# A change to a kernel

A Trainium2 kernel in raw Bass. Each change is traced through the code before it is run; then its result is given, and at the end why.

## The inputs

From the reference program:

~~~python
kernel_name = 'mk_macaron_d1_jaxref_r4_c7fbf4'
~~~

The reference program's inputs, by name, type and shape:

~~~text
L0_attn_hidden_states: float32 [8, 512, 256]
L0_attn_Wq: float32 [256, 256]
L0_attn_bq: float32 [256]
L0_attn_Wk: float32 [256, 256]
L0_attn_bk: float32 [256]
L0_attn_Wv: float32 [256, 256]
L0_attn_bv: float32 [256]
L0_ffn_gamma1: float32 [256]
L0_ffn_Wq: float32 [256, 256]
L0_ffn_bq: float32 [256]
L0_ffn_Wdown: float32 [256, 64]
L0_ffn_bdown: float32 [64]
L0_ffn_Wup: float32 [64, 512]
L0_ffn_bup: float32 [512]
L0_ffn_Wo: float32 [256, 256]
L0_ffn_bo: float32 [256]
L0_ffn_gamma2: float32 [256]
L0_ffn_Wg: float32 [256, 8]
L0_ffn_bg: float32 [8]
L0_ffn_We: float32 [8, 256, 256]
~~~

## The kernel

This version passes the check below. Parts that the changes do not touch are left out, as marked.

~~~python
from contextlib import ExitStack
import concourse.bass as bass
from concourse import mybir
F32 = mybir.dt.float32
F32R = mybir.dt.float32r
ALU = mybir.AluOpType
ACT = mybir.ActivationFunctionType
AX = mybir.AxisListType
P = 128
# ... lines 10 to 17 stand in the diff
    while live:
        live.sort(key=lambda x: x[2] / x[1])
# ... lines 20 to 25 left out
def ffn_plan(B, NT, KC, with_weights):
    plan = []
    put = lambda *piece: plan.append(piece)
# ... lines 29 to 36 left out
    def front(s):
# ... lines 38 to 42 left out
        for p in range(NT // 2):
            put("q", s, p)
            yield
            put("kv", s, p)
            yield
# ... lines 48 to 59 stand in the diff
                put("turn_probs", c - 1)
# ... lines 61 to 71 stand in the diff
            yield
        for k in range(KC):
            put("oT", s, k)
# ... lines 75 to 82 left out
        yield
        for k in range(KC):
# ... lines 85 to 92 stand in the diff
    def experts(s):
        for i in range(NT):
# ... lines 95 to 102 left out
    for step in range(B + 3):
# ... lines 104 to 113 left out
    plan = []
    put = lambda *piece: plan.append(piece)
# ... lines 116 to 156 left out
class Chain:
    def __init__(self, sem):
        self.sem, self.n = sem, 0
    def step(self, ins):
        self.n += 1
        ins.then_inc(self.sem, 1)
def macaron(nc, a, out):
    x_dram = a["L0_attn_hidden_states"]
    B, S, D = x_dram.shape
    NT = S // P
    KC = D // P
    L = a["L0_ffn_Wdown"].shape[1]
    E = a["L0_ffn_We"].shape[0]
# ... lines 170 to 181 stand in the diff
            return ctx.enter_context(nc.semaphore(name))
        def sbt(scope, name, shape, dt=F32):
            return scope.enter_context(nc.sbuf_tensor(name, shape, dt))
# ... lines 185 to 191 stand in the diff
        ones2 = sbt(ctx, "ones2", [P, P], F32R)
        wq = sbt(ctx, "wq", [P, 2, KC, D], F32R)
        wo = sbt(ctx, "wo", [P, 2, KC, D], F32R)
# ... lines 195 to 210 stand in the diff
        dve_own, act_own, pool_own = (Chain(sem(n)) for n in ("dve_own", "act_own", "pool_own"))
        s_const, s_pad, s_consts_dve, s_hi, s_lo = (sem(n) for n in ("s_const", "s_pad", "s_consts_dve", "s_hi", "s_lo"))
# ... lines 213 to 215 left out
        s_q, s_q_turned, s_kv, s_kv_turned = (sem(n) for n in ("s_q", "s_q_turned", "s_kv", "s_kv_turned"))
        s_kvx = {w: sem("s_kvx" + w) for w in "VPA"}
        (s_score, s_sub, s_exp, s_rc, s_pT, s_at, s_attend, s_on) = (
            sem(n) for n in ("s_score", "s_sub", "s_exp", "s_rc", "s_pT", "s_at", "s_attend", "s_on"))
# ... lines 220 to 227 stand in the diff
                             "a_vm", "a_v"))
        (a_score, a_max, a_shift, a_exp, a_total, a_inv, a_norm, a_values, a_ct, a_ctT, a_add) = (
            sem(n) for n in ("a_score", "a_max", "a_shift", "a_exp", "a_total", "a_inv", "a_norm",
                             "a_values", "a_ct", "a_ctT", "a_add"))
        def product(e, out_ap, terms, opened=False):
# ... lines 233 to 240 stand in the diff
        def ffn(tag):
            phase = 0 if tag == "a" else 1
            k0 = phase * B
            plan = ffn_plan(B, NT, KC, phase == 0)
            with ExitStack() as scope:
                def sb(name, shape, dt=F32):
                    return sbt(scope, f"{name}{tag}", shape, dt)
                raw = sb("bn_raw", [P, NT, 6])
                mv = [sb(f"mv{n}", [P, NT, 2]) for n in range(4)]
                rs = [sb(f"rs{n}", [P, 4, NT]) for n in range(4)]
# ... lines 251 to 265 stand in the diff
                xs2 = sb("xs2", [P, NT, D])
# ... lines 267 to 280 stand in the diff
                for n in (KC * 2 * L, KC * D, KC * D, 2 * D, NB):
                    ends.append(ends[-1] + n)
                raw_d = stage[:, ends[0]:ends[1]].rearrange("p (k r l) -> p k r l", k=KC, r=2)
# ... lines 284 to 286 left out
                raw_g = sb("raw_g", [P, KC, E])[:, :, :]
                raw_b = stage[0:2, ends[4]:ends[5]]
                bhi = h2[1][0:2, :, :, :].rearrange("p x k t -> p (x k t)").bitcast(F32)[:, 0:NB]
# ... lines 290 to 296 stand in the diff
                        return s_la_lo, job
                    if name == "q":
                        return s_q_turned, k + piece[2] + 1
                    if name == "kv":
                        return s_kv_turned, k + piece[2] + 1
                    if name == "scores":
                        return s_sub, c
                    if name == "turn_probs":
                        return s_at, c
# ... lines 306 to 327 stand in the diff
                        k = k0 + s
# ... lines 329 to 331 left out
                        if name == "hT":
                            kk = piece[2]
# ... lines 334 to 339 left out
                        elif name == "down":
# ... lines 341 to 343 left out
                            terms = [(wd[:, y_, kk, :], hT[:, x_, kk, :]) for kk in range(KC) for x_, y_ in THREE]
                            product(e, psum[:, b, :], terms).then_inc(s_down, 1)
                        elif name == "q":
                            p = piece[2]
# ... lines 348 to 354 stand in the diff
                        elif name == "kv":
                            p = piece[2]
                            if k == 0 and p == 0:
                                e.wait_ge(s_lo, 4)
# ... lines 359 to 402 stand in the diff
                                pr = 2 * s + i // 2
                                e.wait_ge(s_ot, 2 * k0 + pr + 1)
                                ins = e.transpose(psum[:, b, i * P:(i + 1) * P], ot[pr % 2][:, i % 2, kk * P:(kk + 1) * P],
                                                  ident[:, :])
                            ins.then_inc(s_oT, 1)
                        elif name == "wo":
                            p = piece[2]
# ... lines 410 to 416 stand in the diff
                        elif name == "h2T":
                            kk = piece[2]
                            e.wait_ge(s_xs2, k + 1)
                            for i in range(NT):
                                ins = e.transpose(psum[:, b, i * P:(i + 1) * P], xs2[:, i, kk * P:(kk + 1) * P], ident[:, :])
                            ins.then_inc(s_h2T, 1)
                        elif name == "gate":
# ... lines 424 to 441 stand in the diff
                                if (n - 3) % 2 == 0:
                                    e.wait_ge(s_ev, 4 * (ug // 4) + (ug % 4) // 2 * 2 + 2)
# ... lines 444 to 449 stand in the diff
                        e.wait_ge(load, count)
                        e.wait_ge(s_hi, hi)
# ... lines 452 to 459 stand in the diff
                    for piece in plan:
                        name, s = piece[0], piece[1] if len(piece) > 1 else 0
                        k = k0 + s
# ... lines 463 to 496 left out
                        elif name == "weights_early":
# ... lines 498 to 504 left out
                            e.tensor_tensor(bias[0:2, :], raw_b, bhi, ALU.subtract).then_inc(s_lo, 1)
                            split_lo(wu[:, 1], raw_u, wu[:, 0], l_wu, 32, 4)
                        elif name == "weights_late":
                            split_lo(wo[:, 1], raw_o, wo[:, 0], l_wo, 16, 5)
# ... lines 509 to 516 stand in the diff
                            e.scalar_tensor_tensor(out=hT[:, 1, kk, :], in0=psum[:, b, :], scalar=gam[:, 0, kk:kk + 1],
                                                   in1=hT[:, 0, kk, :].bitcast(F32), op0=ALU.mult,
                                                   op1=ALU.subtract).then_inc(s_hT_lo, 1)
                        elif name == "down":
                            up = slice(L, 2 * L)
                            e.wait_ge(s_la_hi, k + 1)
                            e.scalar_tensor_tensor(out=la[up, :], in0=psum[up, b, :], scalar=bdn[up, 0:1],
                                                   in1=la[up, :].bitcast(F32), op0=ALU.add, op1=ALU.subtract).then_inc(s_la_lo, 1)
                        elif name == "q":
# ... lines 526 to 542 stand in the diff
                                        kv[:, 0].rearrange("p b g d -> p g b d"))
                            e.transpose(kvc[n][:, :, 1, :].rearrange("p r h -> p h r"),
                                        kv[:, 1].rearrange("p b g d -> p d b g")).then_inc(s_kv_turned, 1)
# ... lines 546 to 582 stand in the diff
                            e.wait_ge(s_oT_hi, 2 * k + kk + 1)
                            e.tensor_tensor(oT[:, 1, kk, :], psum[:, b, :], oT[:, 0, kk, :].bitcast(F32),
                                            ALU.subtract).then_inc(s_oT_lo, 1)
# ... lines 586 to 591 left out
                        elif name == "half":
# ... lines 593 to 597 left out
                            e.scalar_tensor_tensor(out=xv, in0=x1[:, :, :].rearrange("p i d -> p (i d)"), scalar=0.5,
                                                   in1=xv, op0=ALU.mult, op1=ALU.add).then_inc(s_xh, 1)
                        elif name == "h2T":
                            kk = piece[2]
                            h = h2[s % 2]
                            e.wait_ge(s_h2_hi, 2 * k + kk + 1)
# ... lines 604 to 612 stand in the diff
                                            ALU.subtract).then_inc(s_gsub, 1)
                        elif name == "gate_softmax":
                            g = gate[s % 2]
                            e.wait_ge(s_gexp, k + 1)
# ... lines 617 to 626 left out
                        elif name == "expert" and piece[3] % 2 == 0:
# ... lines 628 to 631 left out
                            for w in range(2):
# ... lines 633 to 636 left out
                                e.scalar_tensor_tensor(out=xi, in0=psum[:, u % 3, w * D:(w + 1) * D],
# ... lines 638 to 658 stand in the diff
                    def split_hi(dst, src, load, count):
                        e.wait_ge(load, count)
                        e.activation(dst, src, ACT.Copy).then_inc(s_hi, 1)
                    if phase == 0:
                        e.preload_act_table_set("natural_log_exp_and_others")
                    for piece in plan:
                        name, s = piece[0], piece[1] if len(piece) > 1 else 0
                        k = k0 + s
                        b = bank_of.get(piece)
# ... lines 668 to 681 stand in the diff
                                e.wait_ge(l_gam1, 16)
                            if s:
                                e.wait_ge(s_kv, 2 * k)
                            e.wait_ge(s_hT, 2 * k + kk + 1)
                            e.activation(hT[:, 0, kk, :], psum[:, b, :], ACT.Copy, scale=gam[:, 0, kk:kk + 1]).then_inc(s_hT_hi, 1)
                        elif name == "down":
# ... lines 688 to 692 left out
                            e.activation(la[:, :], psum[:, b, :], ACT.Identity, bias=bdn[:, 0:1]).then_inc(s_la_hi, 1)
# ... lines 694 to 709 stand in the diff
                            if s:
                                e.wait_ge(s_wo, 2 * k)
                            e.wait_ge(s_oT, 2 * k + kk + 1)
                            e.activation(oT[:, 0, kk, :], psum[:, b, :], ACT.Copy).then_inc(s_oT_hi, 1)
# ... lines 714 to 726 left out
                        elif name == "h2T":
                            kk = piece[2]
                            if k == 0 and kk == 0:
                                e.wait_ge(l_gam2, 16)
                            if s >= 2:
                                e.wait_ge(s_em, 16 * (k - 1))
                            elif phase == 0:
                                e.wait_ge(s_lo, 3)
# ... lines 735 to 747 stand in the diff
                        elif name == "expert" and piece[3] % 2 == 1:
# ... lines 749 to 757 left out
                def pool_program(e):
                    own = pool_own
                    if phase == 0:
# ... lines 761 to 764 left out
                        own.step(e.memset(half_neg[:, :], -0.5))
                        e.memset(ones2f[:, :], 1.0).then_inc(s_const, 1)
# ... lines 767 to 775 stand in the diff
                        r, nm = rs[s % 4], negm[s % 4]
# ... lines 777 to 793 left out
                            expand(e, s, "P", lambda o, src, m_: e.tensor_scalar(o, src, m_, 1.0, ALU.mult, ALU.mult))
# ... lines 795 to 818 left out
                def sp_program(e):
                    if phase == 0:
# ... lines 821 to 826 left out
                        for r in range(2):
# ... lines 828 to 838 stand in the diff
                        e.dma_start(raw_o, a["L0_ffn_Wo"].rearrange("(k c) n -> c k n", c=P)).then_inc(l_wo, 16)
# ... lines 840 to 853 stand in the diff
                            e.dma_start(out[b].rearrange("(p i) d -> p i d", i=NT), X[:, b, :, :]).then_inc(s_out, 16)
                        e.wait_ge(s_out, 16 * B)
# ... lines 856 to 871 left out
        def attention():
# ... lines 873 to 876 left out
            with ExitStack() as scope:
                def sb(name, shape, dt=F32):
                    return sbt(scope, f"{name}_s", shape, dt)
# ... lines 880 to 885 left out
                hT = sb("hT", [P, 2, KC, S], F32R)
# ... lines 887 to 922 left out
                def pe_program(e):
                    for piece in plan:
                        name, bk = piece[0], bank_of.get(piece)
# ... lines 926 to 933 left out
                        elif name == "qk":
# ... lines 935 to 939 left out
                            terms = [(aw[w][:, y_, k, hg * P:(hg + 1) * P], hT[:, x_, k, :]) for k in range(KC) for x_, y_ in THREE]
                            product(e, psum[:, bk, :], terms).then_inc(a_qk, 1)
                        elif name == "v":
# ... lines 943 to 949 stand in the diff
                        elif name == "score":
                            u, half = piece[1:]
# ... lines 952 to 959 left out
                            for hg in range(NHG):
                                for j in (2 * half, 2 * half + 1):
                                    rows = slice(j * GD, (j + 1) * GD)
# ... lines 963 to 967 left out
                        elif name == "shift":
                            u, half = piece[1:]
# ... lines 970 to 1168 left out
    shape = arrays["in_L0_attn_hidden_states"].shape
# ... lines 1170 to 1173 left out
~~~

## The check

Each version is built for the chip and then run in the instruction-level simulator with its race detector on. The run must end, and the outputs must be finite and agree with the reference within bounds. A version can fail by a data race, a semaphore race, a deadlock, NaN or inf, wrong values, a read of memory that it has not written, or a refusal by the build. The simulator fills memory that was never written with NaN and refuses most reads of bytes that still belong to an earlier tile.

## Change 1, to the kernel above

~~~diff
--- before.py
+++ after.py
@@ -10,8 +10,8 @@
 BANK = 512
 LN_EPS = 1e-5
 RMS_EPS = 1e-6
-W_BACK, W_TOK, W_FRONT = 10, 22, 11
-EXPAND = "VPVAVPAA"
+W_BACK, W_TOK, W_FRONT = 9, 10, 11
+EXPAND = "VPAAVPAV"
 THREE = ((0, 0), (1, 0), (0, 1))
 def interleave(*lists):
     live = [[g, n, 0] for g, n in lists if g is not None]
@@ -48,12 +48,12 @@
         if s + 1 < B:
             yield from norm(s + 1)
     def tokens(s):
-        for c in range(4 * s, 4 * s + 4 if s < B else 4 * s + 1):
+        for c in range(2 * s, 2 * s + 2 if s < B else 2 * s + 1):
             if c == 0:
                 put("expand", 0)
-            if c < 4 * B:
+            if c < 2 * B:
                 put("scores", c)
-                if c == 0:
+                if c == 0 and with_weights:
                     put("split_experts")
                 yield
             if c:
@@ -61,11 +61,11 @@
                 yield
                 put("attend", c - 1)
             yield
-            if c + 1 < 4 * B:
+            if c + 1 < 2 * B:
                 put("expand", c + 1)
             yield
-            if c and c % 2 == 0:
-                put("turn_out", c // 2 - 1)
+            if c:
+                put("turn_out", c - 1)
             yield
     def back(s):
         while ("turn_out", 2 * s + 1) not in plan:
@@ -85,8 +85,6 @@
             put("h2T", s, k)
             yield
         put("gate", s)
-        yield
-        put("gateT", s)
         yield
         put("gate_softmax", s)
         yield
@@ -170,12 +168,13 @@
     H, HD = 16, D // 16
     G = 8
     GD = D // G
-    T8 = P // HD
+    T4 = P // HD // 2
     NR = 32
-    CR = NR // 2
+    HALF = P // 2
+    WIN = 3 * H
     HQ = P // GD
     NHG = G // HQ
-    assert S == BANK and KC == 2 and 2 * L == P and T8 == 8 and HD == 16 and HQ == 4
+    assert S == BANK and KC == 2 and 2 * L == P and T4 == 4 and HD == 16 and HQ == 4
     ctx = ExitStack()
     with ctx:
         def sem(name):
@@ -185,7 +184,8 @@
         psum = ctx.enter_context(nc.psum_tensor("psum", [P, 8, BANK], F32))
         X = sbt(ctx, "X", [P, B, NT, D])
         ident = sbt(ctx, "ident", [P, P])
-        mask8 = sbt(ctx, "mask8", [P, T8])
+        mask8 = sbt(ctx, "mask8", [P, 2 * T4])
+        mask4 = sbt(ctx, "mask4", [P, T4])
         half_neg = sbt(ctx, "half_neg", [P, 8])
         row1 = sbt(ctx, "row1", [2, 1])
         ones2f = sbt(ctx, "ones2f", [2, P])
@@ -195,16 +195,16 @@
         wd = sbt(ctx, "wd", [P, 2, KC, 2 * L], F32R)
         wu = sbt(ctx, "wu", [P, 2, 2 * D], F32R)
         wg = sbt(ctx, "wg", [P, 2, KC, E], F32R)
-        NB = 4 * BANK
-        BQ, BU, BO, BV = 0, BANK, 2 * BANK, 3 * BANK
+        we = sbt(ctx, "we", [P, 2, KC, E, D], F32R)
+        BQ, BU, BO, BV, BG = (0, D), (D, 2 * D), (3 * D, D), (4 * D, D), (5 * D, E)
+        NB = 5 * D + E
         bias = sbt(ctx, "bias", [P, NB], F32R)
         gam = sbt(ctx, "gam", [P, 2, KC])
         bdn = sbt(ctx, "bdn", [P, 1])
-        bgate = sbt(ctx, "bgate", [E, 1])
         abq = sbt(ctx, "abq", [P, 2, KC])
         l_x = [sem(f"l_x{b}") for b in range(B)]
         l_wd, l_gam1, l_bdn, l_wq, l_bias, l_wu = (sem("l_" + n) for n in ("wd", "gam1", "bdn", "wq", "bias", "wu"))
-        l_wo, l_wg, l_gam2, l_bgate, l_abq = (sem("l_" + n) for n in ("wo", "wg", "gam2", "bgate", "abq"))
+        l_wo, l_wg, l_gam2, l_abq = (sem("l_" + n) for n in ("wo", "wg", "gam2", "abq"))
         l_we = [sem(f"l_we{k}") for k in range(KC)]
         l_aw = [sem(f"l_aw{n}") for n in range(3)]
         s_out = sem("s_out")
@@ -220,8 +220,8 @@
         s_onT, s_ot = sem("s_onT"), sem("s_ot")
         (s_oT, s_oT_hi, s_oT_lo, s_x1p, s_wo, s_x1, s_sq, s_ms, s_rms2, s_xh, s_xs2) = (
             sem(n) for n in ("s_oT", "s_oT_hi", "s_oT_lo", "s_x1p", "s_wo", "s_x1", "s_sq", "s_ms", "s_rms2", "s_xh", "s_xs2"))
-        (s_h2T, s_h2_hi, s_h2_lo, s_gl, s_gT, s_gTT, s_gsub, s_gexp, s_gate) = (
-            sem(n) for n in ("s_h2T", "s_h2_hi", "s_h2_lo", "s_gl", "s_gT", "s_gTT", "s_gsub", "s_gexp", "s_gate"))
+        (s_h2T, s_h2_hi, s_h2_lo, s_gl, s_gsub, s_gexp, s_gate) = (
+            sem(n) for n in ("s_h2T", "s_h2_hi", "s_h2_lo", "s_gl", "s_gsub", "s_gexp", "s_gate"))
         s_em, s_ev, s_y, s_xi = (sem(n) for n in ("s_em", "s_ev", "s_y", "s_xi"))
         (a_stat, a_rstd, a_xs, a_hT, a_hT_hi, a_hT_lo, a_qk, a_part, a_vm, a_v) = (
             sem(n) for n in ("a_stat", "a_rstd", "a_xs", "a_hT", "a_hT_hi", "a_hT_lo", "a_qk", "a_part",
@@ -233,8 +233,10 @@
             for n, (l, r) in enumerate(terms):
                 ins = e.matmul(out_ap, l, r, start=(n == 0 and not opened), stop=(n == len(terms) - 1), skip_group_check=opened)
             return ins
-        def open_with_bias(e, bank, at):
-            e.matmul(psum[:, bank, :], ones2[:, :], bias[:, at:at + BANK], start=True, stop=False, skip_group_check=True)
+        def open_with_bias(e, bank, at, times):
+            lo, n = at
+            e.matmul(psum[:, bank, 0:times * n].rearrange("p (t n) -> p t n", t=times), ones2[:, :],
+                     bias[:, lo:lo + n].unsqueeze(1).to_broadcast([P, times, n]), start=True, stop=False, skip_group_check=True)
         def three(hl, i, w):
             cols = slice(i * P, (i + 1) * P)
             return [(hl[:, x, k, cols], w[:, y, k]) for k in range(KC) for x, y in THREE]
@@ -251,15 +253,15 @@
                 xs = sb("xs", [P, NT, D])
                 hT = sb("hT", [P, 2, KC, S], F32R)
                 la = sb("la", [P, S], F32R)
-                qc = [sb(f"qc{n}", [P, NR * H + H]) for n in range(3)]
+                qc = [sb(f"qc{n}", [P, NR // 2, WIN]) for n in range(3)]
                 kvc = [sb(f"kvc{n}", [P, NR, 2, HD]) for n in range(3)]
-                kvx = [sb(f"kvx{n}", [P, CR, 2, T8, HD]) for n in range(2)]
+                kvx = [sb(f"kvx{n}", [P, NR, 2, T4, HD]) for n in range(2)]
                 ex = [sb(f"ex{n}", [P, BANK]) for n in range(2)]
                 mx = [sb(f"mx{n}", [P, NR]) for n in range(2)]
                 sm = [sb(f"sm{n}", [P, NR]) for n in range(2)]
                 rc = [sb(f"rc{n}", [P, NR]) for n in range(3)]
-                at = [sb(f"at{n}", [P, CR * H + H]) for n in range(2)]
-                on = [sb(f"on{n}", [P, BANK]) for n in range(2)]
+                at = [sb(f"at{n}", [P, NR // 2, WIN]) for n in range(2)]
+                on = sb("on", [P, BANK])
                 ot = [sb(f"ot{n}", [P, 2, D]) for n in range(2)]
                 oT = sb("oT", [P, 2, KC, S], F32R)
                 x1 = sb("x1", [P, NT, D])
@@ -267,14 +269,12 @@
                 ssq = [sb(f"ssq{n}", [P, NT]) for n in range(2)]
                 rms = [sb(f"rms{n}", [P, NT]) for n in range(2)]
                 h2 = [sb(f"h2{n}", [P, 2, KC, S], F32R) for n in range(2)]
-                gT = sb("gT", [E, S])
                 gl = sb("gl", [P, NT, E])
                 gs = sb("gs", [P, 3, NT])
                 gate = [sb(f"gate{n}", [P, NT, E]) for n in range(2)]
                 y = sb("y", [P, 4, D])
-                we = sb("we", [P, 2, KC, E, D], F32R)
                 negm = [sb(f"negm{n}", [P, 2, NT]) for n in range(4)]
-                we_raw = [kvx[1][:, k * CR // KC:(k + 1) * CR // KC].rearrange("p r w t d -> p (r w t d)").rearrange(
+                we_raw = [kvx[1][:, k * NR // KC:(k + 1) * NR // KC].rearrange("p r w t d -> p (r w t d)").rearrange(
                     "p (e n) -> p e n", e=E) for k in range(KC)]
                 stage = kvx[0][:, :, :, :, :].rearrange("p r w t d -> p (r w t d)")
                 ends = [0]
@@ -290,7 +290,7 @@
                 def freed_by(piece):
                     name, n = piece[0], piece[1]
                     k, job = 2 * (k0 + n), k0 + n + 1
-                    c, pr = 4 * k0 + n + 1, 2 * k0 + n + 1
+                    c = 2 * k0 + n + 1
                     if name == "hT":
                         return s_hT_lo, k + piece[2] + 1
                     if name == "down":
@@ -306,22 +306,31 @@
                     if name == "attend":
                         return s_on, c
                     if name == "turn_out":
-                        return s_ot, pr
+                        return s_ot, c
                     if name == "oT":
                         return s_oT_lo, k + piece[2] + 1
                     if name == "wo":
                         return s_x1, k + piece[2] + 1
                     if name == "h2T":
                         return s_h2_lo, k + piece[2] + 1
-                    if name == "gate":
-                        return s_gT, job
                     return s_gsub, job
-                ring = [p for p in plan if p[0] in ("hT", "down", "q", "scores", "turn_probs", "attend", "oT", "wo", "h2T",
-                                                    "gate", "gateT")]
+                ring = [p for p in plan if p[0] in ("hT", "down", "q", "turn_probs", "turn_out", "oT", "wo", "h2T",
+                                                    "gate")]
                 bank_of = {p: 5 + (n + 1) % 3 for n, p in enumerate(ring)}
                 before = {p: freed_by(ring[n - 3]) for n, p in enumerate(ring) if n >= 3}
-                wide = [p for p in plan if p[0] in ("kv", "turn_out")]
+                wide = [p for p in plan if p[0] in ("kv", "scores", "attend")]
                 before |= {p: freed_by(wide[n - 1]) for n, p in enumerate(wide) if n >= 1}
+                def windows(e, left, right, w):
+                    for a4 in range(4):
+                        for half in range(2):
+                            for j in range(4):
+                                pi = 4 * a4 + j
+                                for u in range(2):
+                                    rows = slice(u * HALF, (u + 1) * HALF)
+                                    ins = e.matmul(psum[32 * j:32 * j + 32, 3 + u, a4 * HALF:(a4 + 1) * HALF],
+                                                   left[rows, pi, half * H:half * H + 2 * H], right[rows, 2 * pi + half, w, :, :],
+                                                   start=(half == 0), stop=(half == 1), skip_group_check=True)
+                    return ins
                 def pe_program(e):
                     for piece in plan:
                         name, s = piece[0], piece[1] if len(piece) > 1 else 0
@@ -348,7 +357,7 @@
                             if k == 0 and p == 0:
                                 e.wait_ge(s_consts_dve, 3)
                                 e.wait_ge(s_lo, 3)
-                            open_with_bias(e, b, BQ)
+                            open_with_bias(e, b, BQ, 2)
                             for i in (2 * p, 2 * p + 1):
                                 ins = product(e, psum[:, b, (i % 2) * D:(i % 2 + 1) * D], three(hT, i, wq), True)
                             ins.then_inc(s_q, 1)
@@ -359,44 +368,32 @@
                             e.wait_ge(s_la_lo, k + 1)
                             for i in (2 * p, 2 * p + 1):
                                 terms = [(la[:, i * P:(i + 1) * P], wu[:, y_, :]) for y_ in (0, 1)]
-                                open_with_bias(e, 3 + i % 2, BU)
+                                open_with_bias(e, 3 + i % 2, BU, 1)
                                 ins = product(e, psum[:, 3 + i % 2, :], terms, True)
                             ins.then_inc(s_kv, 1)
                         elif name == "scores":
-                            c, cg, pr, half = s, 4 * k0 + s, s // 2, s % 2
+                            c, cg = s, 2 * k0 + s
                             if c == 0:
                                 e.wait_ge(s_pad, 5 * (phase + 1))
                             for w in "VPA":
                                 e.wait_ge(s_kvx[w], cg + 1)
-                            q, kx = qc[pr % 3], kvx[c % 2]
-                            for r in range(CR):
-                                j, a4 = r % 4, r // 4
-                                at0 = (half * CR + r) * H
-                                ins = e.matmul(psum[32 * j:32 * j + 32, b, a4 * P:(a4 + 1) * P], q[:, at0:at0 + 32],
-                                               kx[:, r, 0, :, :], start=True, stop=True)
-                            ins.then_inc(s_score, 1)
+                            windows(e, qc[c % 3], kvx[c % 2], 0).then_inc(s_score, 1)
                         elif name == "turn_probs":
-                            c, cg = s, 4 * k0 + s
+                            c, cg = s, 2 * k0 + s
                             e.wait_ge(s_exp, cg + 1)
                             for a4 in range(4):
                                 ins = e.transpose(psum[:, b, a4 * P:(a4 + 1) * P], ex[c % 2][:, a4 * P:(a4 + 1) * P], ident[:, :])
                             ins.then_inc(s_pT, 1)
                         elif name == "attend":
-                            c, cg = s, 4 * k0 + s
+                            c, cg = s, 2 * k0 + s
                             e.wait_ge(s_at, cg + 1)
-                            for r in range(CR):
-                                j, a4 = r % 4, r // 4
-                                ins = e.matmul(psum[32 * j:32 * j + 32, b, a4 * P:(a4 + 1) * P],
-                                               at[c % 2][:, r * H:r * H + 32], kvx[c % 2][:, r, 1, :, :], start=True, stop=True)
-                            ins.then_inc(s_attend, 1)
+                            windows(e, at[c % 2], kvx[c % 2], 1).then_inc(s_attend, 1)
                         elif name == "turn_out":
-                            pr, prg = s, 2 * k0 + s
-                            for half in range(2):
-                                e.wait_ge(s_on, 2 * prg + half + 1)
-                                for a4 in range(4):
-                                    ins = e.transpose(psum[:, 3 + half, a4 * P:(a4 + 1) * P],
-                                                      on[half][:, a4 * P:(a4 + 1) * P], ident[:, :])
-                                ins.then_inc(s_onT, 1)
+                            c, cg = s, 2 * k0 + s
+                            e.wait_ge(s_on, cg + 1)
+                            for a4 in range(4):
+                                ins = e.transpose(psum[:, b, a4 * P:(a4 + 1) * P], on[:, a4 * P:(a4 + 1) * P], ident[:, :])
+                            ins.then_inc(s_onT, 1)
                         elif name == "oT":
                             kk = piece[2]
                             for i in range(NT):
@@ -410,7 +407,7 @@
                             if k == 0 and p == 0:
                                 e.wait_ge(s_lo, 5)
                             e.wait_ge(s_oT_lo, 2 * k + 2)
-                            open_with_bias(e, b, BO)
+                            open_with_bias(e, b, BO, 2)
                             for i in (2 * p, 2 * p + 1):
                                 ins = product(e, psum[:, b, (i % 2) * D:(i % 2 + 1) * D], three(oT, i, wo), True)
                             ins.then_inc(s_wo, 1)
@@ -424,18 +421,15 @@
                             if k == 0:
                                 e.wait_ge(s_lo, 6)
                             e.wait_ge(s_h2_lo, 2 * k + 2)
-                            terms = [(wg[:, y_, kk, :], h2[s % 2][:, x_, kk, :]) for kk in range(KC) for x_, y_ in THREE]
-                            product(e, psum[0:E, b, :], terms).then_inc(s_gl, 1)
-                        elif name == "gateT":
-                            e.wait_ge(s_gT, k + 1)
+                            open_with_bias(e, b, BG, NT)
                             for i in range(NT):
-                                ins = e.transpose(psum[:, b, i * E:(i + 1) * E], gT[:, i * P:(i + 1) * P], ident[0:E, 0:E])
-                            ins.then_inc(s_gTT, 1)
+                                ins = product(e, psum[:, b, i * E:(i + 1) * E], three(h2[s % 2], i, wg), True)
+                            ins.then_inc(s_gl, 1)
                         elif name == "expert":
                             i, n = piece[2], piece[3]
                             u = 16 * s + 4 * i + n
                             if s == 0 and i == 0 and n == 0:
-                                e.wait_ge(s_lo, 8 if phase == 0 else 13)
+                                e.wait_ge(s_lo, 8)
                             e.wait_ge(s_h2_lo, 2 * k + 2)
                             if u >= 3:
                                 ug = 16 * k0 + u - 3
@@ -444,6 +438,10 @@
                                 else:
                                     e.wait_ge(s_y, 4 * (ug // 4) + (ug % 4) // 2 * 2 + 2)
                             product(e, psum[:, u % 3, :], three(h2[s % 2], i, we[:, :, :, 2 * n:2 * n + 2, :])).then_inc(s_em, 1)
+                def by_half(t):
+                    return t[:, :].rearrange("p (a u t g) -> p a u t g", a=4, u=2, g=H)
+                def by_group(u):
+                    return psum[:, 3 + u, 0:BANK // 2].rearrange("p (a t g) -> p a t g", a=4, g=H)
                 def dve_program(e):
                     own = dve_own
                     def split_lo(dst_lo, src, dst_hi, load, count, hi):
@@ -452,8 +450,9 @@
                         e.tensor_tensor(dst_lo, src, dst_hi.bitcast(F32), ALU.subtract).then_inc(s_lo, 1)
                     if phase == 0:
                         e.wait_ge(s_const, 1)
-                        e.tensor_reduce(mask8[:, :], ident[:, :].rearrange("p (t c) -> p t c", t=T8), AX.X,
-                                        ALU.add).then_inc(s_consts_dve, 1)
+                        own.step(e.tensor_reduce(mask8[:, :], ident[:, :].rearrange("p (t c) -> p t c", c=HD), AX.X, ALU.add))
+                        e.wait_ge(own.sem, own.n)
+                        e.tensor_tensor(mask4[:, :], mask8[:, 0:T4], mask8[:, T4:], ALU.add).then_inc(s_consts_dve, 1)
                         e.tensor_copy(row1[:, :], ident[0:2, 1:2]).then_inc(s_consts_dve, 1)
                         e.wait_ge(s_const, 3)
                         e.tensor_copy(ones2[0:2, :], ones2f[:, :]).then_inc(s_consts_dve, 1)
@@ -509,8 +508,7 @@
                             split_lo(wg[:, 1], raw_g, wg[:, 0], l_wg, 16, 6)
                         elif name == "split_experts":
                             for kk in range(KC):
-                                split_lo(we[:, 1, kk], we_raw[kk], we[:, 0, kk], l_we[kk], 16 * (phase + 1),
-                                         (7 if phase == 0 else 12) + kk)
+                                split_lo(we[:, 1, kk], we_raw[kk], we[:, 0, kk], l_we[kk], 16, 7 + kk)
                         elif name == "hT":
                             kk = piece[2]
                             e.wait_ge(s_hT_hi, 2 * k + kk + 1)
@@ -526,17 +524,17 @@
                             p = piece[2]
                             n = (2 * s + p) % 3
                             if 2 * s + p >= 3:
-                                e.wait_ge(s_score, 2 * (2 * k + p - 3) + 2)
+                                e.wait_ge(s_score, 2 * k + p - 2)
                             e.wait_ge(s_q, 2 * k + p + 1)
                             src = psum[:, b, :].rearrange("p (b h d) -> p h b d", b=2, h=H)
-                            dst = qc[n][:, 0:NR * H].rearrange("p (r h) -> p h r", h=H)
-                            e.transpose(dst, src).then_inc(s_q_turned, 1)
+                            wide_q = qc[n][:, :, :].rearrange("p r (e h) -> p h r e", h=H)
+                            e.transpose(wide_q[:, :, :, 0:3:2], src).then_inc(s_q_turned, 1)
                         elif name == "kv":
                             p = piece[2]
                             n = (2 * s + p) % 3
                             if 2 * s + p >= 3:
                                 for w in "VPA":
-                                    e.wait_ge(s_kvx[w], 2 * (2 * k + p - 3) + 2)
+                                    e.wait_ge(s_kvx[w], 2 * k + p - 2)
                             e.wait_ge(s_kv, 2 * k + p + 1)
                             kv = psum[:, 3:5, :].rearrange("p b (g w d) -> p w b g d", w=2, d=HD)
                             e.transpose(kvc[n][:, :, 0, :].rearrange("p r h -> p h r"),
@@ -546,37 +544,43 @@
                         elif name == "expand":
                             expand(e, s, "V", lambda o, src, m_: e.tensor_scalar(o, src, m_, None, ALU.mult))
                         elif name == "scores":
-                            c, cg = s, 4 * k0 + s
+                            c, cg = s, 2 * k0 + s
                             e_, m_, s_, r_ = ex[c % 2], mx[c % 2], sm[c % 2], rc[c % 3]
-                            ps = psum[:, b, :].rearrange("p (t g) -> p t g", g=H)
-                            ev = e_[:, :].rearrange("p (t g) -> p t g", g=H)
+                            ps = psum[:, 3:5, 0:BANK // 2].rearrange("p u (t g) -> p u t g", g=H)
+                            mu = m_[:, :].rearrange("p (u t) -> p u t", u=2)
                             e.wait_ge(s_score, cg + 1)
-                            own.step(e.tensor_reduce(m_[:, :], ps, AX.X, ALU.max))
+                            own.step(e.tensor_reduce(mu, ps, AX.X, ALU.max))
                             if c >= 2:
                                 e.wait_ge(s_pT, cg - 1)
                             e.wait_ge(own.sem, own.n)
-                            e.tensor_tensor(ev, ps, m_[:, :].unsqueeze(2).to_broadcast([P, NR, H]), ALU.subtract).then_inc(s_sub, 1)
+                            for u in range(2):
+                                ins = e.tensor_tensor(by_half(e_)[:, :, u], by_group(u),
+                                                      mu[:, u].rearrange("p (a t) -> p a t", a=4).unsqueeze(3).to_broadcast(
+                                                          [P, 4, T4, H]), ALU.subtract)
+                            ins.then_inc(s_sub, 1)
                             e.wait_ge(s_exp, cg + 1)
-                            own.step(e.tensor_reduce(s_[:, :], ev, AX.X, ALU.add))
-                            e.wait_ge(own.sem, own.n)
-                            e.reciprocal(r_[:, :], s_[:, :]).then_inc(s_rc, 1)
+                            own.step(e.tensor_reduce(s_[:, :], e_[:, :].rearrange("p (t g) -> p t g", g=H), AX.X, ALU.add))
+                            e.wait_ge(own.sem, own.n)
+                            e.reciprocal(r_[:, :].rearrange("p (u a t) -> p a u t", u=2, a=4),
+                                         s_[:, :].rearrange("p (a u t) -> p a u t", u=2, a=4)).then_inc(s_rc, 1)
                         elif name == "attend":
-                            c, cg = s, 4 * k0 + s
-                            ps = psum[:, b, :].rearrange("p (t d) -> p t d", d=HD)
-                            ov = on[c % 2][:, :].rearrange("p (t d) -> p t d", d=HD)
-                            if c >= 2:
-                                e.wait_ge(s_onT, cg - 1)
+                            c, cg = s, 2 * k0 + s
+                            ru = rc[c % 3][:, :].rearrange("p (u a t) -> p u a t", u=2, a=4)
+                            if c:
+                                e.wait_ge(s_onT, cg)
                             e.wait_ge(s_rc, cg + 1)
                             e.wait_ge(s_attend, cg + 1)
-                            e.tensor_tensor(ov, ps, rc[c % 3][:, :].unsqueeze(2).to_broadcast([P, NR, HD]),
-                                            ALU.mult).then_inc(s_on, 1)
+                            for u in range(2):
+                                ins = e.tensor_tensor(by_half(on)[:, :, u], by_group(u),
+                                                      ru[:, u].unsqueeze(3).to_broadcast([P, 4, T4, HD]), ALU.mult)
+                            ins.then_inc(s_on, 1)
                         elif name == "turn_out":
-                            pr, prg = s, 2 * k0 + s
-                            if pr >= 2:
-                                e.wait_ge(s_oT, 2 * (prg // 2 - 1) + 2)
-                            e.wait_ge(s_onT, 2 * prg + 2)
-                            src = psum[:, 3:5, :].rearrange("p w (r h) -> p h (w r)", h=32)[:, 0:H, :]
-                            dst = ot[pr % 2][:, :, :].rearrange("p b (h d) -> p h b d", h=H)
+                            c, cg = s, 2 * k0 + s
+                            if c >= 2:
+                                e.wait_ge(s_oT, 2 * (cg // 2 - 1) + 2)
+                            e.wait_ge(s_onT, cg + 1)
+                            src = psum[:, b, :].rearrange("p (r h) -> p h r", h=H)
+                            dst = ot[c % 2][:, :, :].rearrange("p b (h d) -> p h b d", h=H)
                             e.transpose(dst, src).then_inc(s_ot, 1)
                         elif name == "oT":
                             kk = piece[2]
@@ -604,9 +608,9 @@
                             e.scalar_tensor_tensor(out=h[:, 1, kk, :], in0=psum[:, b, :], scalar=gam[:, 1, kk:kk + 1],
                                                    in1=h[:, 0, kk, :].bitcast(F32), op0=ALU.mult,
                                                    op1=ALU.subtract).then_inc(s_h2_lo, 1)
-                        elif name == "gateT":
+                        elif name == "gate":
                             pg = psum[:, b, 0:NT * E].rearrange("p (i e) -> p i e", e=E)
-                            e.wait_ge(s_gTT, k + 1)
+                            e.wait_ge(s_gl, k + 1)
                             own.step(e.tensor_reduce(gs[:, 0, :], pg, AX.X, ALU.max))
                             e.wait_ge(own.sem, own.n)
                             e.tensor_tensor(gl[:, :, :], pg, gs[:, 0, :].unsqueeze(2).to_broadcast([P, NT, E]),
@@ -638,21 +642,21 @@
                                                        scalar=gate[s % 2][:, i, 2 * n + w:2 * n + w + 1], in1=xi,
                                                        op0=ALU.mult, op1=ALU.add).then_inc(s_ev, 1)
                 def expand(e, c, who, emit):
-                    cg, pr, half = 4 * k0 + c, c // 2, c % 2
-                    src = kvc[pr % 3][:, half * CR:(half + 1) * CR, :, :].rearrange("p r w d -> p (r w) d")
-                    dst = kvx[c % 2][:, :, :, :, :].rearrange("p r w t d -> p (r w) t d")
+                    cg = 2 * k0 + c
                     if c == 0:
                         e.wait_ge(s_consts_dve, 1)
                         e.wait_ge(s_lo, 6)
                     elif c == 1:
-                        e.wait_ge(s_lo, 8 if phase == 0 else 13)
+                        e.wait_ge(s_lo, 8)
                     else:
                         e.wait_ge(s_attend, cg - 1)
-                    e.wait_ge(s_q_turned, 2 * k0 + pr + 1)
-                    e.wait_ge(s_kv_turned, 2 * k0 + pr + 1)
-                    for t8 in range(T8):
-                        if EXPAND[t8] == who:
-                            ins = emit(dst[:, :, t8, :], src, mask8[:, t8:t8 + 1])
+                    e.wait_ge(s_q_turned, cg + 1)
+                    e.wait_ge(s_kv_turned, cg + 1)
+                    for n, owner in enumerate(EXPAND):
+                        if owner == who:
+                            rows, t4 = slice(n // T4 * NR // 2, (n // T4 + 1) * NR // 2), n % T4
+                            ins = emit(kvx[c % 2][:, rows, :, t4, :].rearrange("p r w d -> p (r w) d"),
+                                       kvc[c % 3][:, rows, :, :].rearrange("p r w d -> p (r w) d"), mask4[:, t4:t4 + 1])
                     ins.then_inc(s_kvx[who], 1)
                 def act_program(e):
                     own = act_own
@@ -668,14 +672,14 @@
                         if name == "weights_early":
                             split_hi(wd[:, 0], raw_d.rearrange("p k r l -> p k (r l)"), l_wd, 32)
                             split_hi(wq[:, 0], raw_q, l_wq, 16)
-                            split_hi(bhi.bitcast(F32R), raw_b, l_bias, 224)
+                            split_hi(bhi.bitcast(F32R), raw_b, l_bias, 160)
                             split_hi(wu[:, 0], raw_u, l_wu, 32)
                         elif name == "weights_late":
                             split_hi(wo[:, 0], raw_o, l_wo, 16)
                             split_hi(wg[:, 0], raw_g, l_wg, 16)
                         elif name == "split_experts":
                             for kk in range(KC):
-                                split_hi(we[:, 0, kk], we_raw[kk], l_we[kk], 16 * (phase + 1))
+                                split_hi(we[:, 0, kk], we_raw[kk], l_we[kk], 16)
                         elif name == "hT":
                             kk = piece[2]
                             if k == 0 and kk == 0:
@@ -694,16 +698,16 @@
                         elif name == "expand":
                             expand(e, s, "A", lambda o, src, m_: e.activation(o, src, ACT.Copy, scale=m_))
                         elif name == "scores":
-                            c, cg = s, 4 * k0 + s
+                            c, cg = s, 2 * k0 + s
                             e.wait_ge(s_sub, cg + 1)
                             e.activation(ex[c % 2][:, :], ex[c % 2][:, :], ACT.Exp, scale=float(HD) ** -0.5).then_inc(s_exp, 1)
                         elif name == "turn_probs":
-                            c, cg = s, 4 * k0 + s
+                            c, cg = s, 2 * k0 + s
                             if c >= 2:
                                 e.wait_ge(s_attend, cg - 1)
                             e.wait_ge(s_pT, cg + 1)
-                            src = psum[:, b, :].rearrange("p (r h) -> p r h", h=32)[:, :, 0:H]
-                            dst = at[c % 2][:, 0:CR * H].rearrange("p (r h) -> p r h", h=H)
+                            src = psum[:, b, :].rearrange("p (r e h) -> p r e h", e=2, h=H)
+                            dst = at[c % 2][:, :, :].rearrange("p r (e h) -> p r e h", h=H)[:, :, 0:3:2, :]
                             e.activation(dst, src, ACT.Copy).then_inc(s_at, 1)
                         elif name == "oT":
                             kk = piece[2]
@@ -735,13 +739,6 @@
                             e.wait_ge(s_h2T, 2 * k + kk + 1)
                             e.activation(h2[s % 2][:, 0, kk, :], psum[:, b, :], ACT.Copy,
                                          scale=gam[:, 1, kk:kk + 1]).then_inc(s_h2_hi, 1)
-                        elif name == "gate":
-                            if k == 0:
-                                e.wait_ge(l_bgate, 16)
-                            if s:
-                                e.wait_ge(s_gTT, k)
-                            e.wait_ge(s_gl, k + 1)
-                            e.activation(gT[:, :], psum[0:E, b, :], ACT.Identity, bias=bgate[:, 0:1]).then_inc(s_gT, 1)
                         elif name == "gate_softmax":
                             e.wait_ge(s_gsub, k + 1)
                             e.activation(gl[:, :, :], gl[:, :, :], ACT.Exp).then_inc(s_gexp, 1)
@@ -767,9 +764,9 @@
                         e.memset(ones2[:, :].bitcast(F32), 0.0).then_inc(s_const, 1)
                         e.memset(bias[:, :].bitcast(F32), 0.0).then_inc(s_const, 1)
                     for q in qc:
-                        e.memset(q[:, NR * H:], 0.0).then_inc(s_pad, 1)
+                        e.memset(q[:, :, H:2 * H], 0.0).then_inc(s_pad, 1)
                     for q in at:
-                        e.memset(q[:, CR * H:], 0.0).then_inc(s_pad, 1)
+                        e.memset(q[:, :, H:2 * H], 0.0).then_inc(s_pad, 1)
                     for piece in plan:
                         name, s = piece[0], piece[1] if len(piece) > 1 else 0
                         k = k0 + s
@@ -828,11 +825,10 @@
                             e.dma_start(bdn[r * L:(r + 1) * L, :],
                                         a["L0_ffn_bdown"].rearrange("(n o) -> n o", o=1)).then_inc(l_bdn, 16)
                         e.dma_start(raw_q, a["L0_ffn_Wq"].rearrange("(k c) n -> c k n", c=P)).then_inc(l_wq, 16)
-                        for at_, name in ((BQ, "L0_ffn_bq"), (BQ + D, "L0_ffn_bq"), (BU, "L0_ffn_bup"), (BO, "L0_ffn_bo"),
-                                          (BO + D, "L0_ffn_bo"), (BV, "L0_attn_bv"), (BV + D, "L0_attn_bv")):
+                        for (lo, n), name in ((BQ, "L0_ffn_bq"), (BU, "L0_ffn_bup"), (BO, "L0_ffn_bo"), (BV, "L0_attn_bv"),
+                                              (BG, "L0_ffn_bg")):
                             for r in range(2):
-                                e.dma_start(raw_b[r:r + 1, at_:at_ + a[name].shape[0]],
-                                            a[name].rearrange("(o n) -> o n", o=1)).then_inc(l_bias, 16)
+                                e.dma_start(raw_b[r:r + 1, lo:lo + n], a[name].rearrange("(o n) -> o n", o=1)).then_inc(l_bias, 16)
                         for r in range(2):
                             e.dma_start(raw_u[r * L:(r + 1) * L, :], a["L0_ffn_Wup"]).then_inc(l_wu, 16)
                         load_x(e, 1)
@@ -840,14 +836,13 @@
                         e.dma_start(raw_g, a["L0_ffn_Wg"].rearrange("(k c) n -> c k n", c=P)).then_inc(l_wg, 16)
                         e.dma_start(gam[:, 1, :], a["L0_ffn_gamma2"].rearrange("(k c) -> c k", c=P),
                                     allow_slow_non_contiguous=True).then_inc(l_gam2, 16)
-                        e.dma_start(bgate[:, :], a["L0_ffn_bg"].rearrange("(n o) -> n o", o=1)).then_inc(l_bgate, 16)
                         for n, name in enumerate(("L0_attn_bq", "L0_attn_bk")):
                             e.dma_start(abq[:, n, :], a[name].rearrange("(k c) -> c k", c=P),
                                         allow_slow_non_contiguous=True).then_inc(l_abq, 16)
                         for b in range(2, B):
                             load_x(e, b)
-                    for k in range(KC):
-                        e.dma_start(we_raw[k], a["L0_ffn_We"][:, k * P:(k + 1) * P, :].rearrange("e c n -> c e n")).then_inc(l_we[k], 16)
+                        for k in range(KC):
+                            e.dma_start(we_raw[k], a["L0_ffn_We"][:, k * P:(k + 1) * P, :].rearrange("e c n -> c e n")).then_inc(l_we[k], 16)
                     if phase == 1:
                         for b in range(B):
                             e.wait_ge(s_xi, 4 * (k0 + b) + 4)
@@ -943,7 +938,7 @@
                             b, n = piece[1:]
                             if b == 0 and n == 0:
                                 e.wait_ge(s_lo, 11)
-                            open_with_bias(e, bk, BV)
+                            open_with_bias(e, bk, BV, 2)
                             for c, i in enumerate(tiles_of[n]):
                                 ins = product(e, psum[:, bk, c * D:(c + 1) * D], three(hT, i, aw[2]), True)
                             ins.then_inc(a_vm, 1)
~~~

### Trace

1. Hunks in order.
 - Constants: `EXPAND`, weights for `interleave`.
 - `tokens`: two `c` per `s` instead of four; `split_experts` only with weights; `turn_out` each `c`. `back` drops `gateT`.
 - `T4`, `WIN=48`, `mask4`; `we` moves to `ctx`; bias pairs, `NB=5D+E`; `bgate` and the `s_gT` semaphores go.
 - `open_with_bias` broadcasts.
 - `qc`/`at` become [P,16,48], `kvx` [P,32,2,4,16], `on` single.
 - `scores`/`attend` move to banks 3 and 4, `turn_out` to ring banks 5-7; `windows` is new.
 - DVE, ACT, Pool and SP follow, with new counts.

2. Plan order, `c` in `tokens(s)`: scores c, turn_probs c-1, attend c-1, expand c+1, turn_out c-1. Two trips give ten yields, matching `W_TOK`=10. The final flush at s=B runs c=2B only, and emits the last three consumers.

3. Does `expand(2s+2)` on DVE precede the `q`/`kv` of the next front, which it waits for? It is put after 8 of 10 yields of `tokens(s)`. The printed `front` puts q0, kv0, q1, kv1 and then the next norm; the lines before them and the step pairing are left out. With weight 11 and a norm still to follow, kv0 lands near the middle, below 0.8. The old code had the same dependency at its end.

4. Could `turn_out(2s)` block? DVE waits `s_oT >= 2*(cg//2-1)+2`, all of oT(s-1). `back(s-1)` is released by `turn_out(2s-1)`, put after 4 of 10 yields. By then `back` stands near 4/9, so it emits its two oT pieces at about 0.44. `turn_out(2s)` comes after 9 of 10, so the order holds.

5. Wide list: kv, scores, attend share banks 3 and 4. PE scores(c+1) waits `s_on` of attend(c-1) or a kv's `s_kv_turned`; attend(c-1) waits `s_sub` of scores(c) or a kv's. Each consumer stands earlier on DVE. DVE `q`(s+1,1) waits `s_score` for c=2s, put in the first turn of `tokens(s)`; `kv` waits the matching `s_kvx`, expanded earlier. No cycle appears.

6. Rotation counts.
 - `kvc`/`qc`: piece 2k+p-3 has global count 2k+p-2, as waited.
 - `kvx[c%2]`: `s_attend >= cg-1` covers c-2.
 - `ex`: `s_pT >= cg-1`. `at`: `s_attend >= cg-1`.
 - `on` is single: attend(c) waits `s_onT >= cg`, turn_out(c-1), which was put one trip earlier. `s_onT` now rises once per piece.

7. Is `windows` right in PSUM? For pi=4*a4+j, half 0 takes columns 0:32, [even q, zero], and half 1 takes 16:48, [zero, odd q]. Half 0 has `start=True`, half 1 accumulates. The Trainium skill's PSUM page says a first matmul clears bits over the whole bank in the written quadrants. In one bank and quadrant only one a4 is open at a time, since `half` completes inside each a4; cleared bits of finished groups do no harm.

8. Do the two row tiles collide? The same page forbids different row tiles writing one bank at once. u=0 uses rows 0:64 and bank 3; u=1 uses rows 64:128 and bank 4. The full-row kv writes are separated by `before`. Output starts 32j and operand starts 0/64 are legal tile positions.

9. Values. Score lands at partition 32j+16half+h, bank 3+u, column 64a4+16t+g. `by_half` stores it at 128a4+64u+16t+g. Turning gives column 128a4+32j+16half+h, which the ACT view reads as r=pi, e=half; `0:3:2` writes columns 0:16 and 32:48. Zeros at 16:32 come from Pool, 3+2=5 increments, matching `s_pad`. For `on`, the turned column is 16*(2pi+half)+h, so `"p (r h)"` has r=2pi+half, the token. The q transpose writes (r,e) as 32 columns per h, the same token order.

10. Softmax order. Maxima are (u a t) in `mu`; sums come from `e_` as (a u t) and `reciprocal` writes (u a t); `ru[:, u]` reads that. Tensor operands have at most three free dimensions. The first half's subtract carries no increment, but ScalarE and VectorE queues are strict FIFO, and the printed kv pair of transposes relies on the same last increment.

11. `expand`: n=0..3 rows 0:16, n=4..7 rows 16:32, t4=n%4; owners V 0,4,7, P 1,5, A 2,3,6. All eight slices are written. r stride 128 equals twice w stride 64, so (r w) merges. `mask4` sums the two halves of `mask8` after its own-chain wait, and raises `s_consts_dve` first; the total of 3 still matches PE.

12. Bias: 0:256, 256:768, 768:1024, 1024:1280, 1280:1288, all filled by DMA; 5*2*16=160 matches `l_bias`. `stage` needs 256+512+512+512+1288=3080 of 4096. `bhi` takes 1288 of 2048. Gate: bias covers NT*E=32 columns with start, products accumulate with `opened`, then `s_gl`; DVE frees the bank with `s_gsub`. The removed `s_gT`/`s_gTT` guarded only `gT`.

13. `we` in phase 1: now in `ctx`, split once, `s_lo` 7 and 8. The DMA sits inside phase 0, `split_experts` is gated, and the waits of 8 hold in both phases. `we_raw` is 16*2*4*16=2048=E*D, and expand c=1 waits for 8.

14. Space. FFN: qc +2880, at +3968, on -2048, gT -2048, bias -3040, so about -288 with the tiny tiles. Attention gains 32 KiB of `we` less 3 KiB of bias; its allocations are left out, so that total cannot be formed. Nothing printed shows an overflow.

15. No printed line gives a fault. The riskiest access is `windows` with two row tiles and two-step accumulation, closed by `psum[32*j:32*j + 32, 3 + u, ...]` and `start=(half == 0)`. What remains is unseen attention space and the four-dimension transpose destination. The forecast is a pass.

Verdict before the run: it passes the check (chance of passing: 78 in 100).

### Result

The version passed the check. It also gave the right result on a Trainium2 chip.

## Why change 1 passed

A near version failed with a data race:

~~~text
PsumBankConflict: PSUM bank conflict (core 0): PE WRITE(psum) and the earlier PE WRITE(psum) both use PSUM bank 4, partitions 0-31, and nothing orders them: the earlier instruction is PE instruction #78 and engine PE is only synchronized with PE instructions through #52. PSUM collision: two Tensor Engine matmuls from different row tiles (stationary operands at SBUF partitions 64 and 0, tiling mode 64x32) write the same PSUM bank quadrant (partitions 0-31 and 0-31) without ordering. The PE array runs different row tiles of one tiling mode concurrently; on trn2 this is NRT error 1004 (PSUM_COLLISION) at 4 or more fp32 columns per matmul and silently wrong sums at 1-2 columns.
[cut]
~~~

From that version to this one (the hunks that bear on the fault; 2 others are left out):

~~~diff
--- before.py
+++ after.py
@@ -322,15 +322,13 @@
                 before |= {p: freed_by(wide[n - 1]) for n, p in enumerate(wide) if n >= 1}
                 def windows(e, left, right, w):
-                    for turn in range(2):
-                        for a in range(2):
-                            for half in range(2):
-                                for j in range(4):
-                                    for u in range(2):
-                                        rows, bank = slice(u * HALF, (u + 1) * HALF), u ^ turn
-                                        pi = 4 * (2 * bank + a) + j
-                                        ins = e.matmul(psum[32 * j:32 * j + 32, 3 + bank, a * P + u * HALF:a * P + (u + 1) * HALF],
-                                                       left[rows, pi, half * H:half * H + 2 * H],
-                                                       right[rows, 2 * pi + half, w, :, :],
-                                                       start=(half == 0), stop=(half == 1), skip_group_check=True)
+                    for a4 in range(4):
+                        for half in range(2):
+                            for j in range(4):
+                                pi = 4 * a4 + j
+                                for u in range(2):
+                                    rows = slice(u * HALF, (u + 1) * HALF)
+                                    ins = e.matmul(psum[32 * j:32 * j + 32, 3 + u, a4 * HALF:(a4 + 1) * HALF],
+                                                   left[rows, pi, half * H:half * H + 2 * H], right[rows, 2 * pi + half, w, :, :],
+                                                   start=(half == 0), stop=(half == 1), skip_group_check=True)
                     return ins
                 def pe_program(e):
~~~

The weakest point is `windows`. It runs two row tiles at once: `rows = slice(u * HALF, (u + 1) * HALF)` puts the stationary operand at SBUF partition 0 or 64. What keeps it right is `psum[32 * j:32 * j + 32, 3 + u, ...]`, which ties the bank to the row tile: rows 0-63 write only bank 3 and rows 64-127 only bank 4.

The near version had `bank = u ^ turn`. In turn 0, u=1 writes bank 4; in turn 1, u=0 writes bank 4, at the same 32 partitions for each j, with no wait between. The message gives exactly this: bank 4, partitions 0-31, stationary operands at 64 and 0, and PE synchronized only through #52 while the earlier write is #78. The pair is likely a turn 0, j=0, u=1 write and a turn 1, j=0, u=0 write; the message does not name source lines.

The rule comes from the message and agrees with the Trainium skill's PSUM page: different row tiles may not access one bank at the same time, and software must order them.

Accumulation also holds. Both halves of a window use the same rows and bank, and `half` finishes before the next `a4` opens that quadrant. Changes of owner (kv, scores, attend) are separated by the `before` waits on `s_sub`, `s_on` and `s_kv_turned`.

The trace in hindsight. The forecast was right. Step 8 decided it: u=0 to bank 3, u=1 to bank 4; step 7 covers the two-step accumulation. One clause is false: step 12 says that the removed `s_gT`/`s_gTT` guarded only `gT`. In the old code `freed_by` also returned `s_gT` to free the gate's ring bank, and DVE waited on `s_gTT` before it read the turned logits in PSUM. In the new code `s_gsub` and `s_gl` do that work, so the conclusion stands. The space sum recounts to 2880 + 3968 - 2048 - 2048 - 3040 = -288 bytes, and the stage sum to 3080 of 4096.

Steps 3 and 4 estimate plan positions from left-out `interleave`, `front` and `back` lines. Step 14 could not total the attention space.

The result settles, for this run, the plan order, the space and the legality of the transpose destination; the chip run gave right values too.

To carry over. When a matmul is split into row tiles at SBUF partitions 0 and 64, list the PSUM bank that each row tile writes across all loop trips. Two row tiles of one tiling mode that reach the same bank and quadrant need a wait or an explicit drain between them, or a bank each.
